# A change to a kernel

A Trainium2 kernel in raw Bass. Each change is traced through the code before it is run; then its result is given, and at the end why.

## The inputs

The reference program's inputs, by name, type and shape:

~~~text
x: float32 [8, 256, 128, 128]
L0_conv_Wq: float32 [256, 256]
L0_conv_bq: float32 [256]
L0_conv_Wk: float32 [256, 256]
L0_conv_bk: float32 [256]
L0_conv_Wv: float32 [256, 256]
L0_conv_bv: float32 [256]
L0_conv_gK: float32 [8, 32]
L0_conv_bK: float32 [8, 32]
L0_conv_gV: float32 [8, 32]
L0_conv_bV: float32 [8, 32]
L0_conv_g_ln: float32 [256]
L0_conv_b_ln: float32 [256]
~~~

## The kernel

This version passes the check below. Parts that the changes do not touch are left out, as marked.

~~~python
from contextlib import ExitStack
import concourse.bass as bass
from concourse import mybir
ALU = mybir.AluOpType
ACT = mybir.ActivationFunctionType
F32 = mybir.dt.float32
F16 = mybir.dt.float16
AX = mybir.AxisListType
P = 128
B = 8
C = 256
CH = C // P
W = 128
ROWS = 128
NPIX = ROWS * W
HEADS = 8
DK = C // HEADS
HPC = HEADS // CH
GTILES = 4
GPIX = GTILES * W
GROUPS = ROWS // GTILES
PAIRS = 2 * GROUPS
UNIT = 2 * GPIX
UNITS = NPIX // UNIT
SPARE = 2
SLOTS = UNITS + SPARE
NUNITS = B * UNITS
HALF = ROWS // 2
EPS = 1e-5
KVR = 4
VROW = C + 1 + C + 1
WBOUND = 64.0
MBOUND = 32768.0
CONSTS = [("ident", P), ("blk8", P), ("pos", 2 * P), ("lrot", P), ("lone", P), ("mask", P), ("sel", HALF), ("ones", P)]
CAT = {}
# ... lines 36 to 39 left out
NCONST = _at
NKEPT = CAT["pos"][1]
def sweep(eng, body, b, head=2):
    for g in range(head):
        body(b, g, g % 2)
    with eng.Fori(head // 2, GROUPS // 2 - 1) as i:
        body(b, 2 * i, 0)
        body(b, 2 * i + 1, 1)
    for g in (GROUPS - 2, GROUPS - 1):
        body(b, g, g % 2)
def ends(g):
    return (isinstance(g, int) and g == 0, isinstance(g, int) and g == GROUPS - 1)
def build(nc, x, Wq, bq, Wk, bk, Wv, bv, gK, bK, gV, bV, g_ln, b_ln, consts, y):
    with ExitStack() as ctx:
        def sb(name, shape, dt=F32):
            return ctx.enter_context(nc.sbuf_tensor(name, shape, dt))
        def sem(name):
            return ctx.enter_context(nc.semaphore(name))
        xr = sb("x_ring", [P, SLOTS, CH, UNIT])
        wkv_hi = sb("wkv_hi", [P, CH, 2 * C], F16)
        wkv_lo = sb("wkv_lo", [P, CH, 2 * C], F16)
        rowpart = sb("rowpart", [P, 2, C], F16)
# ... lines 62 to 77 left out
        kv = [sb(f"kv{i}", [P, 2, VROW]) for i in range(KVR)]
# ... lines 79 to 81 left out
        rstd = sb("rstd", [P, 4, 2 * 2 * HEADS])
        stats = sb("stats", [P, CH, GROUPS, 6])
        obn = sb("obn", [P, 2, GTILES, 6])
        otmp = sb("otmp", [P, 2, 3, GTILES])
        ovar = sb("ovar", [P, 2, GTILES])
        ostd = sb("ostd", [P, 2, GTILES])
        orstd = sb("orstd", [P, 2, GTILES])
        mv = sb("mv", [P, CH, 2])
# ... lines 90 to 96 left out
        eps = sb("eps", [P, 4])
# ... lines 98 to 101 left out
        mmean = sb("mmean", [P, 4])
        z = [s[:].rearrange("p (t c) -> p t c", t=GTILES) for s in sq]
        wout = [t[:].rearrange("p a b -> p (a b)")[:, 0:CH * GPIX].rearrange("p (c t) -> p c t", c=CH) for t in kv[0:2]]
        TEMP_SLOT = SLOTS - 6
        flat = xr[:].rearrange("p s c t -> p (s c t)")[:, TEMP_SLOT * CH * UNIT:]
        def temp(i, n):
            return flat[:, i * 1024:i * 1024 + n]
        wk_in = temp(0, 2 * C).rearrange("p (j c) -> p j c", j=CH)
# ... lines 110 to 123 left out
        ps = ctx.enter_context(nc.psum_tensor("ps", [P, 8, 512], F32))
# ... lines 125 to 128 left out
        def const(name):
            a, b_ = CAT[name]
            return cst[:, a:b_] if b_ <= NKEPT else cst_setup[:, a - NKEPT:b_ - NKEPT]
        ident = const("ident")
        pos = const("pos").rearrange("p (c t) -> p c t", c=CH)
        params_loaded = sem("params_loaded")
        loaded = [sem(f"loaded{i}") for i in range(2)]
        stored = [sem(f"stored{i}") for i in range(2)]
        setup_dve = sem("setup_dve")
        setup_pe = sem("setup_pe")
# ... lines 139 to 143 left out
        stats_done = sem("stats_done")
# ... lines 145 to 154 left out
        summed = sem("summed")
        std_ready = sem("std_ready")
        rstd_ready = sem("rstd_ready")
        k_scaled = sem("k_scaled")
        scored = sem("scored")
        sums_done = sem("sums_done")
        kv_free = sem("kv_free")
        mix_dve = sem("mix_dve")
        mix_pe = sem("mix_pe")
        o_ready = sem("o_ready")
        obn_ready = sem("obn_ready")
        ovar_step = sem("ovar_step")
        ovar_ready = sem("ovar_ready")
        ostd_ready = sem("ostd_ready")
        orstd_ready = sem("orstd_ready")
        z_ready = sem("z_ready")
        t_ready = sem("t_ready")
        w_ready = sem("w_ready")
        y_ready = sem("y_ready")
        x_dram = x.rearrange("b (c p) (k r) w -> b k p c (r w)", p=P, k=UNITS)
        y_dram = y.rearrange("b (c p) (k r) w -> b k p c (r w)", p=P, k=UNITS)
        def slot(n):
            return n % SLOTS
        def x_group(b, g, parity):
            s = slot(UNITS * b + (g - parity) // 2)
            t = slice(parity * GPIX, (parity + 1) * GPIX)
            if isinstance(s, int):
                return xr[:, s, :, t]
            return xr[:, bass.ds(s, 1), :, t].rearrange("p a c t -> p (a c) t")
        def wait_parts_free(eng, b, phase, g):
            if phase == 0:
                if not (isinstance(g, int) and g < 2):
                    eng.wait_ge(kv_proj, PAIRS * b + 2 * g - 2)
            elif isinstance(g, int) and g < 2:
                eng.wait_ge(kv_proj, PAIRS * b + PAIRS)
            else:
                eng.wait_ge(o_ready, GROUPS * b + g - 1)
        block = ctx.enter_context(nc.Block())
        @block.sync
        def _(sp):
            def load(n, par):
                if not isinstance(n, int) or n >= 2:
                    sp.wait_ge(loaded[par], (n - par) // 2 * 16)
                s = slot(n)
                if isinstance(n, int):
                    sp.dma_start(xr[:, s, :, :], x_dram[n // UNITS, n % UNITS]).then_inc(loaded[par], 16)
                else:
                    sp.dma_start(xr[:, bass.ds(s, 1), :, :].rearrange("p a c t -> p (a c) t"),
                                 x_dram[bass.ds(n // UNITS, 1), bass.ds(n % UNITS, 1)].rearrange("a k p c t -> p (a k c) t")
                                 ).then_inc(loaded[par], 16)
            def store(m, par):
                sp.wait_ge(y_ready, 2 * m + 2)
                s = slot(m)
                if isinstance(m, int):
                    sp.dma_start(y_dram[m // UNITS, m % UNITS], xr[:, s, :, :]).then_inc(stored[par], 16)
                else:
                    sp.dma_start(y_dram[bass.ds(m // UNITS, 1), bass.ds(m % UNITS, 1)].rearrange("a k p c t -> p (a k c) t"),
                                 xr[:, bass.ds(s, 1), :, :].rearrange("p a c t -> p (a c) t")
                                 ).then_inc(stored[par], 16)
            def store_and_refill(m, par):
                store(m, par)
                sp.wait_ge(stored[par], ((m - par) // 2 + 1) * 16)
                load(m + SLOTS, (par + SLOTS) % 2)
            sp.dma_start(cst[:], consts[:, 0:NKEPT]).then_inc(params_loaded, 16)
            sp.dma_start(cst_setup, consts[:, NKEPT:NCONST]).then_inc(params_loaded, 16)
            for dst, src in ((wk_in, Wk), (wv_in, Wv), (wq_in, Wq)):
                sp.dma_start(dst, src.rearrange("(j p) c -> p j c", p=P)).then_inc(params_loaded, 16)
            for i, src in enumerate((bk, bv)):
                sp.dma_start(bias_in[:, i * C:(i + 1) * C], src.rearrange("(a c) -> a c", a=1).partition_broadcast(P)
                             ).then_inc(params_loaded, 16)
            for i, src in enumerate((gV, bV)):
                sp.dma_start(gv_in[:, i * C:(i + 1) * C],
                             src.rearrange("h d -> (h d)").rearrange("(a c) -> a c", a=1).partition_broadcast(P)
                             ).then_inc(params_loaded, 16)
            for i, src in enumerate((gK.rearrange("h d -> (h d)"), bK.rearrange("h d -> (h d)"), bq, g_ln, b_ln)):
                sp.dma_start(cols[:, i, :], src.rearrange("(j p) -> p j", p=P), allow_slow_non_contiguous=True
                             ).then_inc(params_loaded, 16)
            for n in range(SLOTS):
                if n == TEMP_SLOT:
                    sp.wait_ge(ring_free, 1)
                load(n, n % 2)
            refills = NUNITS - SLOTS
            with sp.Fori(0, refills // 2) as i:
                store_and_refill(2 * i, 0)
                store_and_refill(2 * i + 1, 1)
            for m in range(refills // 2 * 2, refills):
                store_and_refill(m, m % 2)
            for m in range(refills, NUNITS):
                store(m, m % 2)
            sp.wait_ge(stored[0], NUNITS // 2 * 16)
            sp.wait_ge(stored[1], NUNITS // 2 * 16)
        @block.vector
        def _(dve):
            step = [0]
            def link(ins):
                step[0] += 1
                ins.then_inc(setup_dve, 1)
                dve.wait_ge(setup_dve, step[0])
# ... lines 253 to 278 left out
            def absmax(col, src):
                return dve.tensor_reduce(small[:, col:col + 1], src, AX.XY, ALU.max, apply_absolute_value=True)
# ... lines 281 to 328 left out
                ins = dve.tensor_scalar(bql[:, j, :], ps[:, 5 + j, C:C + P], small[:, 24:25], None, ALU.mult)
            link(ins)
            dve.drain().then_inc(ring_free, 1)
            def unit_stats(b, k, par, parts=((0, 0), (0, 1), (1, 0), (1, 1))):
                n = UNITS * b + k
                dve.wait_ge(loaded[par], (n - par) // 2 * 16 + 16)
                for h, c in parts:
                    xg = x_group(b, 2 * k + h, h)
                    if isinstance(k, int):
                        dst = stats[:, c, 2 * k + h, :]
                    else:
                        dst = stats[:, c, bass.ds(2 * k + h, 1), :].rearrange("p a s -> p (a s)")
                    dve.bn_stats(dst, xg[:, c, :]).then_inc(stats_done, 1)
            def group_norm(b):
                G = 8
                dve.wait_ge(stats_done, 4 * UNITS * b + 4 * UNITS)
                dve.memset(mmean[:, 3:4], 0.0)
                for c in range(CH):
                    ins = dve.bn_aggr(mv[:, c, :], stats[:, c].rearrange("p g s -> p (g s)"))
                ins.then_inc(gn_dve, 1)
                dve.wait_ge(gn_pe, 2 * b + 1)
                dve.tensor_copy(gmean[:], ps[:, 0, 0:CH]).then_inc(gn_dve, 1)
                dve.wait_ge(gn_dve, G * b + 2)
                dve.tensor_tensor(gdev[:], mv[:, :, 0], gmean[:], ALU.subtract).then_inc(gn_dve, 1)
                dve.wait_ge(gn_dve, G * b + 3)
                dve.tensor_tensor(gsq[:], gdev[:], gdev[:], ALU.mult).then_inc(gn_dve, 1)
                dve.wait_ge(gn_dve, G * b + 4)
                dve.tensor_tensor(gvar[:], gsq[:], mv[:, :, 1], ALU.add).then_inc(gn_dve, 1)
                dve.wait_ge(gn_act, b + 1)
                dve.reciprocal(grstd[:], gstd[:]).then_inc(gn_dve, 1)
                dve.wait_ge(gn_dve, G * b + 6)
            def group_shift(b):
                G = 8
                dve.scalar_tensor_tensor(gshift[:], gmean[:], -1.0, grstd[:], ALU.mult, ALU.mult).then_inc(gn_dve, 1)
                dve.wait_ge(kv_free, b + 1)
                dve.wait_ge(gn_dve, G * b + 7)
                for c in range(CH):
                    ins = dve.tensor_scalar(posb[:, c, :], pos[:, c, :], gshift[:, c:c + 1], None, ALU.add)
                ins.then_inc(gn_dve, 1)
                dve.wait_ge(gn_dve, G * b + 8)
            def normalise(b, g, par):
                H = 2 * GROUPS * b + g
                if not (isinstance(g, int) and g < 2):
                    dve.wait_ge(hi_ready, H - 1)
                xg = x_group(b, g, par)
                for c in range(CH):
                    ins = dve.tensor_scalar(u[par][:, c, :], xg[:, c, :], gmean[:, c:c + 1], grstd[:, c:c + 1],
                                            ALU.subtract, ALU.mult)
                ins.then_inc(u_ready, 1)
            def low_part(b, phase, g, par):
                H = 2 * GROUPS * b + GROUPS * phase + g
                dve.wait_ge(hi_ready, H + 1)
                wait_parts_free(dve, b, phase, g)
                dve.tensor_tensor(lo[par][:], u[par][:], hi[par][:], ALU.subtract).then_inc(lo_ready, 1)
            def evacuate(b, p, q):
                Pn = PAIRS * b + p
                dve.wait_ge(kv_proj, Pn + 1)
                if not (isinstance(p, int) and p < KVR):
                    dve.wait_ge(scored, Pn - KVR + 1)
                dst = kv[q][:].rearrange("p t (a c) -> p t a c", a=2)[:, :, :, 0:C]
                src = kv_ps[q % 2].rearrange("p t (a c) -> p t a c", a=2)
                add = kv_add[:].rearrange("p (a c) -> p a c", a=2).unsqueeze(1).broadcast_to([P, 2, 2, C])
                dve.tensor_tensor(dst, src, add, ALU.add).then_inc(kv_evac, 1)
            def sum_squares(b, p, q):
                Pn = PAIRS * b + p
                dve.wait_ge(squared, Pn + 1)
                dve.tensor_reduce(ssum[:, q, :], sq[q % 2][:].rearrange("p (h d) -> p h d", d=DK),
                                  AX.X, ALU.add).then_inc(summed, 1)
            def inverse_std(b, p, q):
                Pn = PAIRS * b + p
                dve.wait_ge(std_ready, Pn + 1)
                dve.reciprocal(rstd[:, q, :], std[:, q, :]).then_inc(rstd_ready, 1)
            def phase1_group(b, g, par):
                p, q = 2 * g, 2 * par
                first, last = ends(g)
                if not last:
                    normalise(b, g + 1, 1 - par)
                evacuate(b, p, q)
                if not first:
                    inverse_std(b, p - 2, (q + 2) % 4)
                if not last:
                    low_part(b, 0, g + 1, 1 - par)
                if not first:
                    sum_squares(b, p - 1, (q + 3) % 4)
                evacuate(b, p + 1, q + 1)
                if not first:
                    inverse_std(b, p - 1, (q + 3) % 4)
                sum_squares(b, p, q)
            def mix(b):
                N = 6
                dve.wait_ge(sums_done, b + 1)
                for j in range(CH):
                    v0, one = (1, 0) if j == 0 else (0, P)
                    dve.tensor_tensor(s_gain[:, j, :], s_ps[j][:, v0:v0 + P], gvm[:, j, :], ALU.mult)
                    ins = dve.tensor_copy(mmean[:, j:j + 1], s_ps[j][:, one:one + 1])
                ins.then_inc(mix_dve, 1)
                dve.wait_ge(mix_dve, N * b + 1)
                for j in range(CH):
                    ins = dve.scalar_tensor_tensor(sprime[:, j, :], bvm[:, j, :], mmean[:, j:j + 1], s_gain[:, j, :],
                                                   ALU.mult, ALU.add)
                ins.then_inc(mix_dve, 1)
                dve.wait_ge(mix_pe, b + 1)
                m_ps = ps[:, 0:3, 0:C]
                dve.tensor_reduce(mmean[:, 0:3], m_ps, AX.X, ALU.add).then_inc(mix_dve, 1)
                dve.wait_ge(mix_dve, N * b + 3)
                for i in range(3):
                    ins = dve.scalar_tensor_tensor(m_cent[:, i, :], mmean[:, i:i + 1].broadcast_to([P, C]), -1.0 / C,
                                                   m_ps[:, i, :], ALU.mult, ALU.add)
                ins.then_inc(mix_dve, 1)
                dve.wait_ge(mix_dve, N * b + 4)
                dve.tensor_copy(m_hi[:, 0:2, :], m_cent[:, 0:2, :])
                dve.tensor_copy(m_hi[0:1, 2, :], m_cent[0:1, 2, :])
                dve.tensor_copy(bias_hi[32:33, :],
                                m_cent[32:33, 2, :]).then_inc(mix_dve, 1)
                dve.wait_ge(mix_dve, N * b + 5)
                dve.tensor_tensor(m_lo[:], m_cent[:, 0:2, :], m_hi[:, 0:2, :], ALU.subtract)
                dve.tensor_tensor(m_hi[32:33, 2, :], m_cent[32:33, 2, :],
                                  bias_hi[32:33, :],
                                  ALU.subtract).then_inc(mix_dve, 1)
                dve.wait_ge(mix_dve, N * b + 6)
            def with_positions(b, g, par):
                H = 2 * GROUPS * b + GROUPS + g
                dve.wait_ge(lo_ready, H - 1)
                xg = x_group(b, g, par)
                row = bass.ds(g * GTILES, GTILES)
                add0 = posb[:, 0, row].unsqueeze(2).broadcast_to([P, GTILES, W])
                add1 = posb[:, 1, :].unsqueeze(1).broadcast_to([P, GTILES, W])
                for c, add in ((0, add0), (1, add1)):
                    ins = dve.scalar_tensor_tensor(u[par][:, c, :].rearrange("p (r w) -> p r w", w=W),
                                                   xg[:, c, :].rearrange("p (r w) -> p r w", w=W),
                                                   grstd[:, c:c + 1], add, ALU.mult, ALU.add)
                ins.then_inc(u_ready, 1)
            def out_stats(b, g, par):
                Gn = GROUPS * b + g
                dve.wait_ge(o_ready, Gn + 1)
                for t in range(GTILES):
                    ins = dve.bn_stats(obn[:, par, t, :], o_ps[par][:, t, :])
                ins.then_inc(obn_ready, 1)
                dve.wait_ge(obn_ready, Gn + 1)
                dve.tensor_tensor(otmp[:, par, 0, :], obn[:, par, :, 1], obn[:, par, :, 4], ALU.subtract)
                dve.tensor_tensor(otmp[:, par, 1, :], obn[:, par, :, 2], obn[:, par, :, 5], ALU.add).then_inc(ovar_step, 1)
                dve.wait_ge(ovar_step, 2 * Gn + 1)
                dve.scalar_tensor_tensor(otmp[:, par, 2, :], otmp[:, par, 0, :], C / 4.0, otmp[:, par, 0, :],
                                         ALU.mult, ALU.mult).then_inc(ovar_step, 1)
                dve.wait_ge(ovar_step, 2 * Gn + 2)
                dve.tensor_tensor(ovar[:, par, :], otmp[:, par, 1, :], otmp[:, par, 2, :], ALU.add).then_inc(ovar_ready, 1)
            def out_rstd(b, g, par):
                Gn = GROUPS * b + g
                dve.wait_ge(ostd_ready, Gn + 1)
                dve.reciprocal(orstd[:, par, :], ostd[:, par, :]).then_inc(orstd_ready, 1)
            def phase2_pair(b, it, more, first=False, last=False):
                for h in range(4):
                    g = 4 * it + h
                    stat = more and not first
                    if not (last and h >= 2):
                        with_positions(b, g + 2, h % 2)
                    out_stats(b, g, h % 2)
                    if stat:
                        unit_stats(b + 1, 2 * it - 2 + h // 2, h // 2, ((h % 2, 0),))
                    out_rstd(b, g, h % 2)
                    if stat:
                        unit_stats(b + 1, 2 * it - 2 + h // 2, h // 2, ((h % 2, 1),))
            def image(b, more):
                group_norm(b)
                normalise(b, 0, 0)
                group_shift(b)
                low_part(b, 0, 0, 0)
                sweep(dve, phase1_group, b)
                inverse_std(b, PAIRS - 2, 2)
                sum_squares(b, PAIRS - 1, 3)
                inverse_std(b, PAIRS - 1, 3)
                for g in range(2):
                    with_positions(b, g, g)
                for g in range(2):
                    low_part(b, 1, g, g)
                mix(b)
                phase2_pair(b, 0, more, first=True)
                with dve.Fori(1, UNITS // 2 - 1) as it:
                    phase2_pair(b, it, more)
                phase2_pair(b, UNITS // 2 - 1, more, last=True)
                if more:
                    unit_stats(b + 1, UNITS - 2, 0)
                    unit_stats(b + 1, UNITS - 1, 1)
            with dve.Fori(0, UNITS // 2) as k:
                unit_stats(0, 2 * k, 0)
                unit_stats(0, 2 * k + 1, 1)
            with dve.Fori(0, B - 1) as b:
                image(b, True)
            image(B - 1, False)
        @block.scalar
        def _(act):
            def high_part(b, phase, g, par):
                H = 2 * GROUPS * b + GROUPS * phase + g
                act.wait_ge(u_ready, H + 1)
                wait_parts_free(act, b, phase, g)
                act.copy(hi[par][:], u[par][:]).then_inc(hi_ready, 1)
            def square(b, p, q):
                Pn = PAIRS * b + p
                act.wait_ge(kv_evac, Pn + 1)
                if not (isinstance(p, int) and p < 2):
                    act.wait_ge(summed, Pn - 1)
                act.activation(sq[q % 2][:].rearrange("p (a c) -> p a c", c=C),
                               kv[q][:].rearrange("p t (a c) -> p (t a) c", a=2)[:, :, 0:C],
                               ACT.Square).then_inc(squared, 1)
            def ones_in_k(b, p, q):
                Pn = PAIRS * b + p
                act.wait_ge(squared, Pn + 1)
                k31 = kv[q][:, :, 0:C].rearrange("p t (h d) -> p t h d", d=DK)[:, :, :, DK - 1]
                act.copy(k31, eps[:, 3:4].unsqueeze(1).broadcast_to([P, 2, HEADS])).then_inc(k_ones, 1)
            def kv_std(b, p, q):
                Pn = PAIRS * b + p
                act.wait_ge(summed, Pn + 1)
                act.activation(std[:, q, :], ssum[:, q, :], ACT.Sqrt, bias=eps[:, 1:2], scale=1.0 / DK).then_inc(std_ready, 1)
            def phase1_group(b, g, par):
                p, q = 2 * g, 2 * par
                first, last = ends(g)
                if not last:
                    high_part(b, 0, g + 1, 1 - par)
                square(b, p, q)
                if not first:
                    kv_std(b, p - 1, (q + 3) % 4)
                ones_in_k(b, p, q)
                square(b, p + 1, q + 1)
                kv_std(b, p, q)
                ones_in_k(b, p + 1, q + 1)
            def normalise_out(b, g, par):
                Gn = GROUPS * b + g
                act.wait_ge(ovar_ready, Gn + 1)
                act.activation(ostd[:, par, :], ovar[:, par, :], ACT.Sqrt, bias=eps[:, 2:3], scale=1.0 / C).then_inc(ostd_ready, 1)
                act.wait_ge(orstd_ready, Gn + 1)
                if not (isinstance(g, int) and g < 2):
                    act.wait_ge(t_ready, Gn - 1)
                for t in range(GTILES):
                    ins = act.activation(z[par][:, t, :], o_ps[par][:, t, :], ACT.Copy, scale=orstd[:, par, t:t + 1])
                ins.then_inc(z_ready, 1)
            def gain_bias(b, g, par):
                Gn = GROUPS * b + g
                act.wait_ge(t_ready, Gn + 1)
                if not (isinstance(g, int) and g < 2):
                    act.wait_ge(y_ready, Gn - 1)
                for c in range(CH):
                    ins = act.activation(wout[par][:, c, :], t_ps[par][:, c, :], ACT.Identity,
                                         bias=cols[:, 4, c:c + 1], scale=cols[:, 3, c:c + 1])
                ins.then_inc(w_ready, 1)
            def phase2_group(b, g, par):
                if not (isinstance(g, int) and g >= GROUPS - 2):
                    high_part(b, 1, g + 2, par)
                if not (isinstance(g, int) and g < 2):
                    gain_bias(b, g - 2, par)
                normalise_out(b, g, par)
            with act.Fori(0, B) as b:
                act.wait_ge(gn_pe, 2 * b + 2)
                act.activation(gstd[:], ps[:, 0, 2:2 + CH], ACT.Sqrt, bias=eps[:, 0:1]).then_inc(gn_act, 1)
                high_part(b, 0, 0, 0)
                sweep(act, phase1_group, b)
# ... lines 584 to 590 left out
        def _(pool):
            pool.wait_ge(max_ready, 1)
            pool.partition_all_reduce(max_all[:], max_in[:], P, bass.bass_isa.ReduceOp.max).then_inc(setup_pool, 1)
            def scale_pair(b, p, q):
                Pn = PAIRS * b + p
                pool.wait_ge(rstd_ready, Pn + 1)
                r = rstd[:, q, :].rearrange("p (t a h) -> p t a h", t=2, a=2)
                k = kv[q][:, :, 0:C].rearrange("p t (h d) -> p t h d", d=DK)[:, :, :, 0:DK - 1]
                pool.tensor_tensor(k, k, r[:, :, 0, :].unsqueeze(3).broadcast_to([P, 2, HEADS, DK - 1]), ALU.mult
                                   ).then_inc(k_scaled, 1)
                v = kv[q][:, :, C + 1:2 * C + 1].rearrange("p t (h d) -> p t h d", d=DK)
                pool.tensor_tensor(v, v, r[:, :, 1, :].unsqueeze(3).broadcast_to([P, 2, HEADS, DK]), ALU.mult
                                   ).then_inc(k_scaled, 1)
            def low_part(b, g, par):
                H = 2 * GROUPS * b + GROUPS + g
                pool.wait_ge(hi_ready, H + 1)
                wait_parts_free(pool, b, 1, g)
                pool.tensor_tensor(lo[par][:], u[par][:], hi[par][:], ALU.subtract).then_inc(lo_ready, 1)
            def residual(b, g, par):
                Gn = GROUPS * b + g
                pool.wait_ge(w_ready, Gn + 1)
                xg = x_group(b, g, par)
                pool.tensor_tensor(xg, xg, wout[par], ALU.add).then_inc(y_ready, 1)
            def phase2_group(b, g, par):
                if not (isinstance(g, int) and g >= GROUPS - 2):
                    low_part(b, g + 2, par)
                if not (isinstance(g, int) and g < 2):
                    residual(b, g - 2, par)
            def ones_beside_v():
                one = eps[:, 3:4].unsqueeze(1).broadcast_to([P, 4, 1])
                for i in range(2):
                    ins = pool.tensor_tensor(kv[i][:].rearrange("p t (a c) -> p (t a) c", a=2)[:, :, C:C + 1],
                                             one, one, ALU.mult)
                ins.then_inc(kv_free, 1)
            with pool.Fori(0, B) as b:
                for q in range(4):
                    scale_pair(b, q, q)
                with pool.Fori(1, PAIRS // 4) as i:
                    for q in range(4):
                        scale_pair(b, 4 * i + q, q)
                sweep(pool, phase2_group, b)
                residual(b, GROUPS - 2, 0)
                residual(b, GROUPS - 1, 1)
                pool.wait_ge(y_ready, GROUPS * b + GROUPS)
                ones_beside_v()
        @block.tensor
        def _(pe):
# ... lines 638 to 671 left out
            def project_pair(b, g, h, par):
                Pn = PAIRS * b + 2 * g + h
                H = 2 * GROUPS * b + g
                if h == 0:
                    pe.wait_ge(lo_ready, H + 1)
                if not (isinstance(g, int) and g == 0):
                    pe.wait_ge(kv_evac, Pn - 1)
                for t in range(2):
                    mm = project(b, g, 2 * h + t, par, kv_ps[h][:, t, :])
                mm.then_inc(kv_proj, 1)
            def scores(b, p, q):
                Pn = PAIRS * b + p
                pe.wait_ge(k_scaled, 2 * Pn + 2)
                pe.wait_ge(k_ones, Pn + 1)
                for t in range(2):
                    for j in range(CH):
                        v0 = C + j * (P + 1)
                        mm = pe.matmul(s_ps[j], kv[q][:, t, j * P:(j + 1) * P], kv[q][:, t, v0:v0 + P + 1],
                                       start=False, stop=False, skip_group_check=True)
                mm.then_inc(scored, 1)
            def phase1_group(b, g, par):
                q = 2 * par
                score = not (isinstance(g, int) and g < 2)
                if score:
                    scores(b, 2 * g - 4, q)
                project_pair(b, g, 0, par)
                if score:
                    scores(b, 2 * g - 3, q + 1)
                project_pair(b, g, 1, par)
                if isinstance(g, int) and g == 1:
                    pe.wait_ge(kv_free, b + 1)
                    for j in range(CH):
                        pe.matmul(s_ps[j], zero16[:, 0:P], zero16[:], start=True, stop=False, skip_group_check=True)
            def project_out(b, g, par):
                H = 2 * GROUPS * b + GROUPS + g
                Gn = GROUPS * b + g
                pe.wait_ge(lo_ready, H + 1)
                if not (isinstance(g, int) and g < 2):
                    pe.wait_ge(z_ready, Gn - 1)
                for t in range(GTILES):
                    px = slice(t * W, (t + 1) * W)
# ... lines 713 to 721 left out
            def transpose_back(b, g, par):
                Gn = GROUPS * b + g
                pe.wait_ge(z_ready, Gn + 1)
                if not (isinstance(g, int) and g < 2):
                    pe.wait_ge(w_ready, Gn - 1)
                for t in range(GTILES):
                    for c in range(CH):
                        mm = pe.transpose(t_ps[par][:, c, t * W:(t + 1) * W], z[par][:, t, c * P:(c + 1) * P], ident)
                mm.then_inc(t_ready, 1)
            def phase2_group(b, g, par):
                project_out(b, g, par)
                if not (isinstance(g, int) and g < 2):
                    transpose_back(b, g - 2, par)
# ... lines 735 to 759 left out
    def put(name, a):
        out[:, CAT[name][0]:CAT[name][1]] = a
# ... lines 762 to 783 left out
_INS = ["x", "L0_conv_Wq", "L0_conv_bq", "L0_conv_Wk", "L0_conv_bk", "L0_conv_Wv", "L0_conv_bv", "L0_conv_gK",
        "L0_conv_bK", "L0_conv_gV", "L0_conv_bV", "L0_conv_g_ln", "L0_conv_b_ln"]
def kernel(**inputs):
# ... lines 787 to 792 left out
    for name in _INS:
        a = _np.ascontiguousarray(inputs[name])
        arrays[f"in_{name}_dram"] = a
        args.append(nc.dram_tensor(f"in_{name}_dram", a.shape, _mybir.dt.from_np(a.dtype), kind="ExternalInput").ap())
    arrays["consts_dram"] = _constants()
    args.append(nc.dram_tensor("consts_dram", (P, NCONST), _mybir.dt.float32, kind="ExternalInput").ap())
    args.append(nc.dram_tensor("out_0_dram", (B, C, ROWS, W), _mybir.dt.float32, kind="ExternalOutput").ap())
# ... lines 800 to 803 left out
~~~

## The check

Each version is built for the chip and then run in the instruction-level simulator with its race detector on. The run must end, and the outputs must be finite and agree with the reference within bounds. A version can fail by a data race, a semaphore race, a deadlock, NaN or inf, wrong values, a read of memory that it has not written, or a refusal by the build. The simulator fills memory that was never written with NaN and refuses most reads of bytes that still belong to an earlier tile. The race detector takes semaphore waits and drains, with what follows from them, as order. Queue order serves between TensorE's matmuls and transposes, except in the row-tile case below; on another engine it does not order a compute instruction's write after an earlier compute instruction's read, whatever the distance. It also counts as data races, when nothing orders them, two engines on one PSUM bank and 32-partition quadrant, reads included; two matmuls from different row tiles of one tiling mode into one bank and quadrant; and two Pool instructions in which different Q7 cores both read or both write the same 16 partitions, the cores being counted from each operand's start partition. A wait on an engine's compute instruction covers its earlier compute instructions. Most reads of SBUF or PSUM bytes last written under another tensor's name are refused, padding included.

## Change 1, to the kernel above

~~~diff
--- before.py
+++ after.py
@@ -20,11 +20,9 @@
 GPIX = GTILES * W
 GROUPS = ROWS // GTILES
 PAIRS = 2 * GROUPS
-UNIT = 2 * GPIX
-UNITS = NPIX // UNIT
-SPARE = 2
-SLOTS = UNITS + SPARE
-NUNITS = B * UNITS
+SPARE = 4
+SLOTS = GROUPS + SPARE
+NGROUPS = B * GROUPS
 HALF = ROWS // 2
 EPS = 1e-5
 KVR = 4
@@ -55,7 +53,7 @@
             return ctx.enter_context(nc.sbuf_tensor(name, shape, dt))
         def sem(name):
             return ctx.enter_context(nc.semaphore(name))
-        xr = sb("x_ring", [P, SLOTS, CH, UNIT])
+        xr = sb("x_ring", [P, SLOTS, CH, GPIX])
         wkv_hi = sb("wkv_hi", [P, CH, 2 * C], F16)
         wkv_lo = sb("wkv_lo", [P, CH, 2 * C], F16)
         rowpart = sb("rowpart", [P, 2, C], F16)
@@ -82,8 +80,7 @@
         rstd = sb("rstd", [P, 4, 2 * 2 * HEADS])
         stats = sb("stats", [P, CH, GROUPS, 6])
         obn = sb("obn", [P, 2, GTILES, 6])
-        otmp = sb("otmp", [P, 2, 3, GTILES])
-        ovar = sb("ovar", [P, 2, GTILES])
+        omv = sb("omv", [P, 2, GTILES, 2])
         ostd = sb("ostd", [P, 2, GTILES])
         orstd = sb("orstd", [P, 2, GTILES])
         mv = sb("mv", [P, CH, 2])
@@ -102,8 +99,8 @@
         mmean = sb("mmean", [P, 4])
         z = [s[:].rearrange("p (t c) -> p t c", t=GTILES) for s in sq]
         wout = [t[:].rearrange("p a b -> p (a b)")[:, 0:CH * GPIX].rearrange("p (c t) -> p c t", c=CH) for t in kv[0:2]]
-        TEMP_SLOT = SLOTS - 6
-        flat = xr[:].rearrange("p s c t -> p (s c t)")[:, TEMP_SLOT * CH * UNIT:]
+        TEMP_SLOT = SLOTS - 12
+        flat = xr[:].rearrange("p s c t -> p (s c t)")[:, TEMP_SLOT * CH * GPIX:]
         def temp(i, n):
             return flat[:, i * 1024:i * 1024 + n]
         wk_in = temp(0, 2 * C).rearrange("p (j c) -> p j c", j=CH)
@@ -132,7 +129,7 @@
         ident = const("ident")
         pos = const("pos").rearrange("p (c t) -> p c t", c=CH)
         params_loaded = sem("params_loaded")
-        loaded = [sem(f"loaded{i}") for i in range(2)]
+        loaded = [sem(f"loaded{i}") for i in range(4)]
         stored = [sem(f"stored{i}") for i in range(2)]
         setup_dve = sem("setup_dve")
         setup_pe = sem("setup_pe")
@@ -163,7 +160,6 @@
         mix_pe = sem("mix_pe")
         o_ready = sem("o_ready")
         obn_ready = sem("obn_ready")
-        ovar_step = sem("ovar_step")
         ovar_ready = sem("ovar_ready")
         ostd_ready = sem("ostd_ready")
         orstd_ready = sem("orstd_ready")
@@ -171,16 +167,16 @@
         t_ready = sem("t_ready")
         w_ready = sem("w_ready")
         y_ready = sem("y_ready")
-        x_dram = x.rearrange("b (c p) (k r) w -> b k p c (r w)", p=P, k=UNITS)
-        y_dram = y.rearrange("b (c p) (k r) w -> b k p c (r w)", p=P, k=UNITS)
-        def slot(n):
-            return n % SLOTS
-        def x_group(b, g, parity):
-            s = slot(UNITS * b + (g - parity) // 2)
-            t = slice(parity * GPIX, (parity + 1) * GPIX)
-            if isinstance(s, int):
-                return xr[:, s, :, t]
-            return xr[:, bass.ds(s, 1), :, t].rearrange("p a c t -> p (a c) t")
+        x_dram = x.rearrange("b (c p) (k r) w -> b k p c (r w)", p=P, k=GROUPS)
+        y_dram = y.rearrange("b (c p) (k r) w -> b k p c (r w)", p=P, k=GROUPS)
+        def dram_group(t, n):
+            if isinstance(n, int):
+                return t[n // GROUPS, n % GROUPS]
+            return t[bass.ds(n // GROUPS, 1), bass.ds(n % GROUPS, 1)].rearrange("a k p c t -> p (a k c) t")
+        def ring_group(n):
+            if isinstance(n, int):
+                return xr[:, n % SLOTS]
+            return xr[:, bass.ds(n % SLOTS, 1)].rearrange("p a c t -> p (a c) t")
         def wait_parts_free(eng, b, phase, g):
             if phase == 0:
                 if not (isinstance(g, int) and g < 2):
@@ -192,29 +188,17 @@
         block = ctx.enter_context(nc.Block())
         @block.sync
         def _(sp):
-            def load(n, par):
-                if not isinstance(n, int) or n >= 2:
-                    sp.wait_ge(loaded[par], (n - par) // 2 * 16)
-                s = slot(n)
-                if isinstance(n, int):
-                    sp.dma_start(xr[:, s, :, :], x_dram[n // UNITS, n % UNITS]).then_inc(loaded[par], 16)
-                else:
-                    sp.dma_start(xr[:, bass.ds(s, 1), :, :].rearrange("p a c t -> p (a c) t"),
-                                 x_dram[bass.ds(n // UNITS, 1), bass.ds(n % UNITS, 1)].rearrange("a k p c t -> p (a k c) t")
-                                 ).then_inc(loaded[par], 16)
-            def store(m, par):
-                sp.wait_ge(y_ready, 2 * m + 2)
-                s = slot(m)
-                if isinstance(m, int):
-                    sp.dma_start(y_dram[m // UNITS, m % UNITS], xr[:, s, :, :]).then_inc(stored[par], 16)
-                else:
-                    sp.dma_start(y_dram[bass.ds(m // UNITS, 1), bass.ds(m % UNITS, 1)].rearrange("a k p c t -> p (a k c) t"),
-                                 xr[:, bass.ds(s, 1), :, :].rearrange("p a c t -> p (a c) t")
-                                 ).then_inc(stored[par], 16)
-            def store_and_refill(m, par):
-                store(m, par)
-                sp.wait_ge(stored[par], ((m - par) // 2 + 1) * 16)
-                load(m + SLOTS, (par + SLOTS) % 2)
+            def load(n, q):
+                if not isinstance(n, int) or n >= 4:
+                    sp.wait_ge(loaded[q], (n - q) // 4 * 16)
+                sp.dma_start(ring_group(n), dram_group(x_dram, n)).then_inc(loaded[q], 16)
+            def store(m, q):
+                sp.wait_ge(y_ready, m + 1)
+                sp.dma_start(dram_group(y_dram, m), ring_group(m)).then_inc(stored[q % 2], 16)
+            def store_and_refill(m, q):
+                store(m, q)
+                sp.wait_ge(stored[(q + 1) % 2], ((m - 1) - (q + 1) % 2) // 2 * 16 + 16)
+                load(m - 1 + SLOTS, (q - 1 + SLOTS) % 4)
             sp.dma_start(cst[:], consts[:, 0:NKEPT]).then_inc(params_loaded, 16)
             sp.dma_start(cst_setup, consts[:, NKEPT:NCONST]).then_inc(params_loaded, 16)
             for dst, src in ((wk_in, Wk), (wv_in, Wv), (wq_in, Wq)):
@@ -232,17 +216,18 @@
             for n in range(SLOTS):
                 if n == TEMP_SLOT:
                     sp.wait_ge(ring_free, 1)
-                load(n, n % 2)
-            refills = NUNITS - SLOTS
-            with sp.Fori(0, refills // 2) as i:
-                store_and_refill(2 * i, 0)
-                store_and_refill(2 * i + 1, 1)
-            for m in range(refills // 2 * 2, refills):
-                store_and_refill(m, m % 2)
-            for m in range(refills, NUNITS):
-                store(m, m % 2)
-            sp.wait_ge(stored[0], NUNITS // 2 * 16)
-            sp.wait_ge(stored[1], NUNITS // 2 * 16)
+                load(n, n % 4)
+            store(0, 0)
+            refills = NGROUPS - SLOTS
+            with sp.Fori(0, refills // 4) as i:
+                for q in range(1, 5):
+                    store_and_refill(4 * i + q, q % 4)
+            for m in range(refills // 4 * 4 + 1, refills + 1):
+                store_and_refill(m, m % 4)
+            for m in range(refills + 1, NGROUPS):
+                store(m, m % 4)
+            sp.wait_ge(stored[0], NGROUPS // 2 * 16)
+            sp.wait_ge(stored[1], NGROUPS // 2 * 16)
         @block.vector
         def _(dve):
             step = [0]
@@ -329,19 +314,18 @@
                 ins = dve.tensor_scalar(bql[:, j, :], ps[:, 5 + j, C:C + P], small[:, 24:25], None, ALU.mult)
             link(ins)
             dve.drain().then_inc(ring_free, 1)
-            def unit_stats(b, k, par, parts=((0, 0), (0, 1), (1, 0), (1, 1))):
-                n = UNITS * b + k
-                dve.wait_ge(loaded[par], (n - par) // 2 * 16 + 16)
-                for h, c in parts:
-                    xg = x_group(b, 2 * k + h, h)
-                    if isinstance(k, int):
-                        dst = stats[:, c, 2 * k + h, :]
+            def group_stats(b, g, q, chunks=range(CH)):
+                n = GROUPS * b + g
+                dve.wait_ge(loaded[q], (n - q) // 4 * 16 + 16)
+                for c in chunks:
+                    if isinstance(g, int):
+                        dst = stats[:, c, g, :]
                     else:
-                        dst = stats[:, c, bass.ds(2 * k + h, 1), :].rearrange("p a s -> p (a s)")
-                    dve.bn_stats(dst, xg[:, c, :]).then_inc(stats_done, 1)
+                        dst = stats[:, c, bass.ds(g, 1), :].rearrange("p a s -> p (a s)")
+                    dve.bn_stats(dst, ring_group(n)[:, c, :]).then_inc(stats_done, 1)
             def group_norm(b):
                 G = 8
-                dve.wait_ge(stats_done, 4 * UNITS * b + 4 * UNITS)
+                dve.wait_ge(stats_done, CH * GROUPS * b + CH * GROUPS)
                 dve.memset(mmean[:, 3:4], 0.0)
                 for c in range(CH):
                     ins = dve.bn_aggr(mv[:, c, :], stats[:, c].rearrange("p g s -> p (g s)"))
@@ -370,15 +354,15 @@
                 H = 2 * GROUPS * b + g
                 if not (isinstance(g, int) and g < 2):
                     dve.wait_ge(hi_ready, H - 1)
-                xg = x_group(b, g, par)
+                xg = ring_group(GROUPS * b + g)
                 for c in range(CH):
                     ins = dve.tensor_scalar(u[par][:, c, :], xg[:, c, :], gmean[:, c:c + 1], grstd[:, c:c + 1],
                                             ALU.subtract, ALU.mult)
                 ins.then_inc(u_ready, 1)
-            def low_part(b, phase, g, par):
-                H = 2 * GROUPS * b + GROUPS * phase + g
+            def low_part(b, g, par):
+                H = 2 * GROUPS * b + g
                 dve.wait_ge(hi_ready, H + 1)
-                wait_parts_free(dve, b, phase, g)
+                wait_parts_free(dve, b, 0, g)
                 dve.tensor_tensor(lo[par][:], u[par][:], hi[par][:], ALU.subtract).then_inc(lo_ready, 1)
             def evacuate(b, p, q):
                 Pn = PAIRS * b + p
@@ -401,20 +385,36 @@
             def phase1_group(b, g, par):
                 p, q = 2 * g, 2 * par
                 first, last = ends(g)
-                if not last:
-                    normalise(b, g + 1, 1 - par)
+                if last:
+                    evacuate(b, p, q)
+                    inverse_std(b, p - 2, (q + 2) % 4)
+                    sum_squares(b, p - 1, (q + 3) % 4)
+                    inverse_std(b, p - 1, (q + 3) % 4)
+                    sum_squares(b, p, q)
+                    inverse_std(b, p, q)
+                    evacuate(b, p + 1, q + 1)
+                    sum_squares(b, p + 1, q + 1)
+                    inverse_std(b, p + 1, q + 1)
+                    scale_v(b, p + 1, q + 1)
+                    return
+                normalise(b, g + 1, 1 - par)
                 evacuate(b, p, q)
                 if not first:
                     inverse_std(b, p - 2, (q + 2) % 4)
-                if not last:
-                    low_part(b, 0, g + 1, 1 - par)
+                low_part(b, g + 1, 1 - par)
                 if not first:
                     sum_squares(b, p - 1, (q + 3) % 4)
                 evacuate(b, p + 1, q + 1)
                 if not first:
                     inverse_std(b, p - 1, (q + 3) % 4)
                 sum_squares(b, p, q)
-            def mix(b):
+            def scale_v(b, p, q):
+                dve.wait_ge(rstd_ready, PAIRS * b + p + 1)
+                v = kv[q][:, :, C + 1:2 * C + 1].rearrange("p t (h d) -> p t h d", d=DK)
+                r = rstd[:, q, :].rearrange("p (t a h) -> p t a h", t=2, a=2)
+                dve.tensor_tensor(v, v, r[:, :, 1, :].unsqueeze(3).broadcast_to([P, 2, HEADS, DK]), ALU.mult
+                                  ).then_inc(k_scaled, 1)
+            def mix(b, meanwhile):
                 N = 6
                 dve.wait_ge(sums_done, b + 1)
                 for j in range(CH):
@@ -427,6 +427,7 @@
                     ins = dve.scalar_tensor_tensor(sprime[:, j, :], bvm[:, j, :], mmean[:, j:j + 1], s_gain[:, j, :],
                                                    ALU.mult, ALU.add)
                 ins.then_inc(mix_dve, 1)
+                meanwhile()
                 dve.wait_ge(mix_pe, b + 1)
                 m_ps = ps[:, 0:3, 0:C]
                 dve.tensor_reduce(mmean[:, 0:3], m_ps, AX.X, ALU.add).then_inc(mix_dve, 1)
@@ -449,7 +450,7 @@
             def with_positions(b, g, par):
                 H = 2 * GROUPS * b + GROUPS + g
                 dve.wait_ge(lo_ready, H - 1)
-                xg = x_group(b, g, par)
+                xg = ring_group(GROUPS * b + g)
                 row = bass.ds(g * GTILES, GTILES)
                 add0 = posb[:, 0, row].unsqueeze(2).broadcast_to([P, GTILES, W])
                 add1 = posb[:, 1, :].unsqueeze(1).broadcast_to([P, GTILES, W])
@@ -458,60 +459,51 @@
                                                    xg[:, c, :].rearrange("p (r w) -> p r w", w=W),
                                                    grstd[:, c:c + 1], add, ALU.mult, ALU.add)
                 ins.then_inc(u_ready, 1)
-            def out_stats(b, g, par):
+            def out_stats(b, g, par, between):
                 Gn = GROUPS * b + g
                 dve.wait_ge(o_ready, Gn + 1)
                 for t in range(GTILES):
                     ins = dve.bn_stats(obn[:, par, t, :], o_ps[par][:, t, :])
                 ins.then_inc(obn_ready, 1)
                 dve.wait_ge(obn_ready, Gn + 1)
-                dve.tensor_tensor(otmp[:, par, 0, :], obn[:, par, :, 1], obn[:, par, :, 4], ALU.subtract)
-                dve.tensor_tensor(otmp[:, par, 1, :], obn[:, par, :, 2], obn[:, par, :, 5], ALU.add).then_inc(ovar_step, 1)
-                dve.wait_ge(ovar_step, 2 * Gn + 1)
-                dve.scalar_tensor_tensor(otmp[:, par, 2, :], otmp[:, par, 0, :], C / 4.0, otmp[:, par, 0, :],
-                                         ALU.mult, ALU.mult).then_inc(ovar_step, 1)
-                dve.wait_ge(ovar_step, 2 * Gn + 2)
-                dve.tensor_tensor(ovar[:, par, :], otmp[:, par, 1, :], otmp[:, par, 2, :], ALU.add).then_inc(ovar_ready, 1)
+                between()
+                for t in range(GTILES):
+                    ins = dve.bn_aggr(omv[:, par, t, :], obn[:, par, t, :])
+                ins.then_inc(ovar_ready, 1)
             def out_rstd(b, g, par):
                 Gn = GROUPS * b + g
                 dve.wait_ge(ostd_ready, Gn + 1)
                 dve.reciprocal(orstd[:, par, :], ostd[:, par, :]).then_inc(orstd_ready, 1)
-            def phase2_pair(b, it, more, first=False, last=False):
+            def phase2_four(b, it, more, first=False, last=False):
                 for h in range(4):
                     g = 4 * it + h
-                    stat = more and not first
+                    stat = more and not (first and h < 2)
                     if not (last and h >= 2):
                         with_positions(b, g + 2, h % 2)
-                    out_stats(b, g, h % 2)
                     if stat:
-                        unit_stats(b + 1, 2 * it - 2 + h // 2, h // 2, ((h % 2, 0),))
+                        out_stats(b, g, h % 2, lambda: group_stats(b + 1, g - 2, (h + 2) % 4, (0,)))
+                        group_stats(b + 1, g - 2, (h + 2) % 4, (1,))
+                    else:
+                        out_stats(b, g, h % 2, lambda: dve.memset(mmean[:, 3:4], 0.0))
                     out_rstd(b, g, h % 2)
-                    if stat:
-                        unit_stats(b + 1, 2 * it - 2 + h // 2, h // 2, ((h % 2, 1),))
             def image(b, more):
                 group_norm(b)
                 normalise(b, 0, 0)
                 group_shift(b)
-                low_part(b, 0, 0, 0)
+                low_part(b, 0, 0)
                 sweep(dve, phase1_group, b)
-                inverse_std(b, PAIRS - 2, 2)
-                sum_squares(b, PAIRS - 1, 3)
-                inverse_std(b, PAIRS - 1, 3)
-                for g in range(2):
-                    with_positions(b, g, g)
-                for g in range(2):
-                    low_part(b, 1, g, g)
-                mix(b)
-                phase2_pair(b, 0, more, first=True)
-                with dve.Fori(1, UNITS // 2 - 1) as it:
-                    phase2_pair(b, it, more)
-                phase2_pair(b, UNITS // 2 - 1, more, last=True)
+                with_positions(b, 0, 0)
+                mix(b, lambda: with_positions(b, 1, 1))
+                phase2_four(b, 0, more, first=True)
+                with dve.Fori(1, GROUPS // 4 - 1) as it:
+                    phase2_four(b, it, more)
+                phase2_four(b, GROUPS // 4 - 1, more, last=True)
                 if more:
-                    unit_stats(b + 1, UNITS - 2, 0)
-                    unit_stats(b + 1, UNITS - 1, 1)
-            with dve.Fori(0, UNITS // 2) as k:
-                unit_stats(0, 2 * k, 0)
-                unit_stats(0, 2 * k + 1, 1)
+                    for g in (GROUPS - 2, GROUPS - 1):
+                        group_stats(b + 1, g, g % 4)
+            with dve.Fori(0, GROUPS // 4) as k:
+                for h in range(4):
+                    group_stats(0, 4 * k + h, h)
             with dve.Fori(0, B - 1) as b:
                 image(b, True)
             image(B - 1, False)
@@ -548,13 +540,16 @@
                 if not first:
                     kv_std(b, p - 1, (q + 3) % 4)
                 ones_in_k(b, p, q)
+                if last:
+                    kv_std(b, p, q)
                 square(b, p + 1, q + 1)
-                kv_std(b, p, q)
+                if not last:
+                    kv_std(b, p, q)
                 ones_in_k(b, p + 1, q + 1)
             def normalise_out(b, g, par):
                 Gn = GROUPS * b + g
                 act.wait_ge(ovar_ready, Gn + 1)
-                act.activation(ostd[:, par, :], ovar[:, par, :], ACT.Sqrt, bias=eps[:, 2:3], scale=1.0 / C).then_inc(ostd_ready, 1)
+                act.activation(ostd[:, par, :], omv[:, par, :, 1], ACT.Sqrt, bias=eps[:, 2:3]).then_inc(ostd_ready, 1)
                 act.wait_ge(orstd_ready, Gn + 1)
                 if not (isinstance(g, int) and g < 2):
                     act.wait_ge(t_ready, Gn - 1)
@@ -598,6 +593,8 @@
                 k = kv[q][:, :, 0:C].rearrange("p t (h d) -> p t h d", d=DK)[:, :, :, 0:DK - 1]
                 pool.tensor_tensor(k, k, r[:, :, 0, :].unsqueeze(3).broadcast_to([P, 2, HEADS, DK - 1]), ALU.mult
                                    ).then_inc(k_scaled, 1)
+                if isinstance(p, int) and p == PAIRS - 1:
+                    return
                 v = kv[q][:, :, C + 1:2 * C + 1].rearrange("p t (h d) -> p t h d", d=DK)
                 pool.tensor_tensor(v, v, r[:, :, 1, :].unsqueeze(3).broadcast_to([P, 2, HEADS, DK]), ALU.mult
                                    ).then_inc(k_scaled, 1)
@@ -609,7 +606,7 @@
             def residual(b, g, par):
                 Gn = GROUPS * b + g
                 pool.wait_ge(w_ready, Gn + 1)
-                xg = x_group(b, g, par)
+                xg = ring_group(GROUPS * b + g)
                 pool.tensor_tensor(xg, xg, wout[par], ALU.add).then_inc(y_ready, 1)
             def phase2_group(b, g, par):
                 if not (isinstance(g, int) and g >= GROUPS - 2):
@@ -625,9 +622,13 @@
             with pool.Fori(0, B) as b:
                 for q in range(4):
                     scale_pair(b, q, q)
-                with pool.Fori(1, PAIRS // 4) as i:
+                with pool.Fori(1, PAIRS // 4 - 1) as i:
                     for q in range(4):
                         scale_pair(b, 4 * i + q, q)
+                for q in range(4):
+                    scale_pair(b, PAIRS - 4 + q, q)
+                low_part(b, 0, 0)
+                low_part(b, 1, 1)
                 sweep(pool, phase2_group, b)
                 residual(b, GROUPS - 2, 0)
                 residual(b, GROUPS - 1, 1)
~~~

### Trace

1. Diff inventory.
   - Constants: 18 slots of 1024 pixels become 36 slots of 512, and units become groups.
   - `otmp`, `ovar` and `ovar_step` go; `omv` [P,2,4,2] arrives.
   - `TEMP_SLOT` becomes 24.
   - `loaded` gets four semaphores; `dram_group` and `ring_group` replace the views.
   - SP: stores per group, with the refill one store behind.
   - DVE: `group_stats`; phase-0-only `low_part`; a reordered last `phase1_group`; new `scale_v`, which increments `k_scaled`; `mix(b, meanwhile)`; `out_stats` with `bn_aggr`; `phase2_four`.
   - ACT: `kv_std` moves earlier in the last group; `Sqrt` reads `omv`.
   - Pool: skips v of pair 63; takes `low_part` 0 and 1 of phase 2; its loop ends earlier, with four explicit pairs.

2. Space and setup views. Old ring: 18·2·1024·4 = 147456 bytes per partition. New: 36·2·512·4 = 147456. The temporary area starts at element 24·1024 = 24576, formerly 12·2048 = 24576. Load 24 waits `ring_free`. The layout closes.

3. Do loads share a semaphore in flight? `load(n, q)` waits `(n - q) // 4 * 16`: n=4 waits 16 on `loaded[0]`, n=39 waits 144 on `loaded[3]`. That is every earlier load of the residue, so one is in flight. `group_stats` waits 16 more; for n=32, q=0 it waits 144, the ninth load. Closed by that wait.

4. Stores and refills. `refills` = 220, and the Fori makes 55 trips. m=1: store 1, wait `stored[0]` ≥ 16 (store 0), load 36 with q=(1-1+36)%4=0. m=4: q=0, wait `stored[1]` ≥ (3-1)//2·16+16 = 32 (stores 1 and 3), load 39 with q=35%4=3. m=220: load 255. Stores 221 to 255 follow, and the final waits ask 128·16 each. Store m+1 is issued only after m-1 finished within the loop, so partial counts do not mix; the tail has only the total as a wait.

5. Can the refill deadlock the statistics? At DVE group g, `group_stats(b+1, g-2)` needs load 32(b+1)+g-2, hence store 32b+g-5, hence the residual of group g-5. Pool does that in its group g-3 after `low_part(g-1)`, whose u came at DVE step g-3. PE transposes g-5 in its group g-3 and ACT gains it there. All lie before DVE step g. No cycle.

6. `out_stats`. `bn_stats` fills `obn`, `obn_ready` is waited, then `bn_aggr` writes mean and variance. `omv[:, par, :, 1]` is the variance, so dropping `scale=1.0 / C` matches: the old sum was the squared deviation sum. Rewriting `omv[par]` at g+2 follows `out_rstd`, which waited for ACT's `ostd_ready`. The memset of `mmean[:, 3:4]` touches an otherwise unused column, and each repeat follows a wait on later DVE work. The lambdas use `g` immediately.

7. Statistics. Count per image: 2·32 = 64, as `CH * GROUPS`. DVE covers g=0 (h=2 of the first four) through 29, then 30 and 31. Rewriting `stats` follows the `bn_aggr` of `group_norm` through `gn_dve` waits. Closed.

8. `lo_ready` from two engines. Pool's phase-2 low 0 waits `hi_ready` 64b+33, which needs ACT's high part, which needs `u_ready` from `with_positions(b,0,0)`. That DVE instruction stands after DVE low part 31, so the wait covers it. `wait_parts_free` also asks for all 64 projections. The next image's DVE low parts follow the last `o_ready`, which needed the last Pool low part. Increments are ordered.

9. `mix` with `with_positions(b, 1, 1)` inside. It waits `lo_ready` ≥ 64b+32, already due from DVE. It writes `u[1]` and uses `posb` and `grstd`, not `mmean`. Pool reaches its low parts after its scaling, and `with_positions(b,2)` waits 64b+33, Pool's low 0, whose inputs are already issued. No cycle.

10. Last phase-1 group, p=62. DVE: evacuate 62, inverse 60, sum 61, inverse 61, sum 62, inverse 62, evacuate 63, sum 63, inverse 63, `scale_v`. ACT: square 62, std 61, ones 62, std 62, square 63, ones 63. Each wait finds its producer earlier; std 63 is in left-out lines, as its former consumer needed. No deadlock shows.

11. `k_scaled` now has two incrementing engines. Take b=0. Pool gives 2 per pair for pairs 0 to 62 (126 in all), then 1 for k of pair 63. DVE gives 1 in `scale_v`. The total of 128 agrees with `pe.wait_ge(k_scaled, 2 * Pn + 2)` for Pn=63. But what orders DVE's one against Pool's?

12. DVE before `scale_v`: `evacuate` of 63 waits `scored` ≥ 63-4+1 = 60, so pairs 0 to 59 are scored and Pool has given at least 120. Then `squared` ≥ 64, `std_ready` ≥ 64 and its own `rstd_ready` ≥ 64. ACT's `square` waits `kv_evac` and `summed`, both from DVE; `kv_std` waits `summed`. None waits on Pool for pairs 60, 61 or 62.

13. So Pool may still be inside pair 60 when DVE increments. PE's `scores(60)` waits `k_scaled` ≥ 122. Pool's k of 60 gives 121 and DVE's v of 63 gives 122: the wait opens although Pool's v of 60 is unfinished. The same holds for 124 at pair 61 and 126 at pair 62: k of 62 makes 125, and DVE makes 126 while v of 62 is pending. `k_ones` comes from ACT and says nothing of Pool's v.

14. Does another PE wait close it? `scores` has only `k_scaled` and `k_ones`. The waits beside it in `project_pair` are `lo_ready` and `kv_evac`, both from DVE. None covers Pool's v. The count therefore does not identify which increments arrived. Pool being slow at two-input elementwise work (the Trainium skill, GPSIMD Engine Reference, puts it about twice as slow as the Vector engine) makes the lag plausible.

15. Other effects of `scale_v`: Pool's k of 63 and DVE's v of 63 are disjoint columns of `kv[3]`; ACT's square of 63 is ordered through `squared`. Both inputs and output are SBUF, starting at partition 0. The operands are legal.

16. Weighing. The ring, the statistics, `lo_ready` and the order of the last group all close. What remains is `k_scaled`: the waits for pairs 60 to 62 can be met by different sets of increments. The missing order exists on every schedule, first in image 0. A data race on v in `kv[q]` between Pool and PE is the consequence, but the ambiguous wait itself comes first. The forecast is a semaphore race.

Verdict before the run: it fails with a semaphore race (chance of passing: 6 in 100).

### Result

The version failed with a semaphore race.

~~~text
SemaphoreRace: DVE (I-1043) increments semaphore 128:k_scaled from 126 to 127 and is not ordered after PE (I-3544)'s wait for it >= 122, which can be met by Pool (I-2860) (incremented it to 121), Pool (I-2861) (incremented it to 122) and also by Pool (I-2860) (incremented it to 121) and this update: on hardware the wait may pass after either.
~~~

## Trying a fix

Step 13 found it: PE's wait for 122 is that of pair 60, Pool (I-2860) and (I-2861) are that pair's k and v, and DVE (I-1043) is `scale_v` of pair 63. Its increment must follow Pool's first 126; a wait there also covers pairs 61 and 62.

~~~diff
--- before.py
+++ after.py
@@ -411,4 +411,5 @@
             def scale_v(b, p, q):
                 dve.wait_ge(rstd_ready, PAIRS * b + p + 1)
+                dve.wait_ge(k_scaled, 2 * (PAIRS * b + p))
                 v = kv[q][:, :, C + 1:2 * C + 1].rearrange("p t (h d) -> p t h d", d=DK)
                 r = rstd[:, q, :].rearrange("p (t a h) -> p t a h", t=2, a=2)
~~~

With p = 63 the new wait asks 128b + 126, exactly Pool's increments through pair 62. DVE's increment then follows all that the waits of pairs 60 to 62 count, and pair 63 needs both remaining ones. Pool reaches that count from `inverse_std` calls placed before `scale_v`, so no cycle appears, and the next image's increments follow through `rstd_ready`. The total stays 128 per image. The remaining risk is a second fault hidden by the first, in the ring or the left-out tail. Chance of passing: 87 in 100.

The patched version passed the check.

The run confirms that ordering DVE's increment behind pair 62 clears the race; no chip ran the patched version. It cures the fault with more order than the data need: v of pair 63 and `with_positions(b, 0, 0)` now wait for Pool, and that overlap is given up. A semaphore for DVE alone would also serve, so "must follow" is too strong. "exactly Pool's increments" holds for b = 0; later counts include DVE's b earlier ones.

## Why change 1 failed

The rule comes from the message: different increments can meet one wait for a sum, so an increment that the wait did not count, and that can stand in for a missing one, has to be ordered after the wait or after the increments that it counted. In the passing kernel Pool alone raised `k_scaled`, in program order.

A chip can be harmed too: by the code, PE may read v of pair 60 before Pool has scaled it. How often is not run.

The trace in hindsight. Steps 11 to 13 decided it, with the two sources, the bound of 120 and the count of 122; they hold. The recount of 220 refills, 55 trips, the waits of 144, `stored` at 16 and 32, and 126 + 1 + 1 = 128 agrees with the code.

Step 10 leaves std 63 to left-out lines. Step 14 does not show the calls of `scores` for pairs 60 to 63, which are also left out; the message confirms for pair 60's wait that no wait there orders DVE's increment. The patched version keeps the ring, the statistics, the `lo_ready` handover and the last group's order of work, adding one wait in it, which settles those doubts for the check. No second fault was named.

To carry over. When part of a producer's work moves to another engine but keeps incrementing the same counting semaphore, check each earlier threshold for whether the new engine's increment can stand in for a missing one; a correct final total does not show this.
